# A change to a kernel

A Trainium2 kernel in raw Bass. Each change is traced through the code before it is run; then its result is given, and at the end why.

## The inputs

From the reference program:

~~~python
kernel_name = 'mk_gnn_preln_d1_gnn_r64_1d5726'
~~~

The reference program's inputs, by name, type and shape:

~~~text
x: float32 [50000, 128]
src: int32 [25000]
dst: int32 [25000]
edge_attr_42: float32 [25000, 42]
edge_weight: float32 [25000]
node_vec: float32 [50000]
L0_gnn_w_rel1: float32 [10, 128, 128]
L0_gnn_root1: float32 [128, 128]
L0_gnn_b1: float32 [128]
L0_gnn_w_rel2: float32 [10, 128, 128]
L0_gnn_root2: float32 [128, 128]
L0_gnn_b2: float32 [128]
~~~

## The kernel

This version passes the check below. Parts that the changes do not touch are left out, as marked.

~~~python
import concourse.bass as bass
from concourse import mybir
from contextlib import ExitStack, nullcontext
F32, I32, U8 = mybir.dt.float32, mybir.dt.int32, mybir.dt.uint8
ALU, ACT, AX = mybir.AluOpType, mybir.ActivationFunctionType, mybir.AxisListType
P = 128
N, C, E, R = 50000, 128, 25000, 10
ATTR, REL0 = 42, 16
EPS = 1e-5
K = 8
HT = K // 2
HC = HT * C
GROUP = K * P
J = -(-E // P)
TAIL_P, TAIL_J = E // J, E % J
JH = J // 2
NG = -(-N // GROUP)
OVER = (NG * GROUP - N) // K
USED = (E + R * (P - 1)) // P
TILES = -(-USED // K) * K
EG = TILES // K
LAST = USED - (EG - 1) * K
SLOTS = TILES * P
HR = TILES // 2
SPARE = 2 * GROUP
KEY = 1 << 16
PADKEY = R * KEY
TROWS = -(-(SLOTS + 2) // P) * P
SKIP = 1 << 20
LATE = 3
assert J % 2 == 0 and JH < TAIL_J and (NG * GROUP - N) % K == 0 and NG % 4 == 1 and EG % 2 == 0 and 2 * (EG - 2) == NG - 1 and HR <= P
def wait(eng, sem, value):
    if not (isinstance(value, int) and value <= 0):
        eng.wait_ge(sem, value)
def alone(eng, ticks):
    eng.sem_inc(ticks, 1)
class Own:
    def __init__(self, eng, sem):
        self.eng, self.sem, self.base, self.n = eng, sem, 0, 0
    def done(self, ins):
        ins.then_inc(self.sem, 1)
        self.n += 1
        self.eng.wait_ge(self.sem, self.base + self.n)
    def mark(self, ins):
        ins.then_inc(self.sem, 1)
        self.n += 1
        return self.n
    def until(self, n):
        self.eng.wait_ge(self.sem, self.base + n)
    def enter(self, i, per):
        self.start = self.base + self.n if self.n or isinstance(self.base, int) else self.start
        self.base, self.per, self.n = self.start + i * per, per, 0
    def leave(self, times):
        assert self.n == self.per, (self.n, self.per)
        self.base, self.n = self.start + times * self.per, 0
def build(nc, x, src, dst, attr, w_rel1, root1, b1, w_rel2, root2, b2, out):
    ctx = ExitStack()
    with ctx:
        def sb(name, shape, dt=F32):
            return ctx.enter_context(nc.sbuf_tensor(name, shape, dt))
        def sem(name):
            return ctx.enter_context(nc.semaphore(name))
        def dram(name, shape, dt=F32):
            return nc.dram_tensor(name, shape, dt, kind="Internal").ap()
# ... lines 65 to 72 left out
        msg2 = sb("msg2", [P, TILES, C])
        scratch = msg2[:, :, :].rearrange("p t c -> p (t c)")
        at = [0]
        def carve(n, dt=F32):
            at[0] += n
            assert at[0] <= TILES * C
            v = scratch[:, at[0] - n:at[0]]
            return v if dt is F32 else v.bitcast(dt)
# ... lines 81 to 95 left out
        def halves(dt=F32):
            return carve(2 * P, dt).rearrange("p (h i) -> p h i", h=2)
# ... lines 98 to 107 left out
        rel_c, power, flag = carve(TILES), carve(TILES), carve(TILES)
        flag_f, packed, packed_f = carve(EG), carve(TILES), carve(TILES // HT)
        shift4, full, full_f, full_n = carve(TILES), carve(LAST), carve(1), carve(1)
        rec_first = carve(2 * K * 2).rearrange("p (k c) -> p k c", c=2)
        rec_last = carve(K * 2).rearrange("p (k c) -> p k c", c=2)
        key_first, key_last = rec_first[:, :, 1], rec_last[:, :, 1]
        low_i, low, low_rel_i, low_rel = carve(2 * K, I32), carve(2 * K), carve(2 * K, I32), carve(2 * K)
        high_i, high, open_end, meet = carve(K, I32), carve(K), carve(K), carve(1)
        top = carve(1)
        below, over = (carve(2 * K * K).rearrange("p (t u) -> p t u", t=K) for _ in range(2))
        same_b = carve(2 * P // 4, U8).rearrange("p (h i) -> p h i", h=2)
        src_all, aim_all = sb("src_all", [P, TILES + 2 * K], I32), sb("aim_all", [P, TILES], I32)
        rc_all = sb("rc_all", [P, TILES])
        rels = sb("rels", [1, TILES // HT], I32)
        starts = sb("starts", [1, EG + 3], I32)
        mask = sb("mask", [P, EG, GROUP], U8)
        g_idx, s_idx = sb("g_idx", [P, 2, K], I32), sb("s_idx", [P, 2, K], I32)
        eg, eh = sb("eg", [P, 2, K, C]), sb("eh", [P, 2, K, C])
        ehT = eh[:, :, :, :].rearrange("p a k c -> p a (k c)")
        sums = sb("sums", [P, 2, GROUP])
        msg = sb("msg", [P, 2, K, C])
        dx = sb("dx", [P, K, C])[:, :, :]
        x_ring = [dx, msg[:, 0], eg[:, 0], eg[:, 1]]
        dh = sb("dh", [P, 2, K, C])
        dT = sb("dT", [P, 2, GROUP])
        do = sb("do", [P, 2, K, C])
        d_st = e_st = sb("d_st", [P, K, 6])
        d_mv, e_mv = sb("d_mv", [P, 2, K, 2]), sb("e_mv", [P, 2, K, 2])
        d_neg, d_sd, d_rs = sb("d_neg", [P, 2, K]), sb("d_sd", [P, 2, K]), sb("d_rs", [P, 2, K])
        e_neg, e_sd, e_rs = sb("e_neg", [P, 2, K]), sb("e_sd", [P, 2, K]), sb("e_rs", [P, 2, K])
        ps = [ctx.enter_context(nc.psum_tensor(f"bank{n}", [P, HC], F32)) for n in range(8)]
        Td, Te, Md, Me = ps[0:2], ps[2:4], ps[4:6], ps[6:8]
        S = {}
        for name in ("rec_out attr_in attr_in2 ids_in consts_in made pads_set filled spare_zero rec_ready offs sorted "
                     "last_in p1_done cur_in m_in keys_in tops_t tops_in tops_b src_T metaT mask_out meta x_kept d2_x "
                     "d1_mean d1_std d1_relu d1_T d1_hT d1_M d1_evac "
                     "next e1_mean e1_std e1_par e1_relu e1_T e1_scan e1_M e1_evac "
                     "d2_T d2_hT d2_M d2_evac e2_relu e2_T e2_scan e2_M e2_evac staged "
                     "dve_own pool_own dve_ticks pool_ticks").split():
            S[name] = sem(name)
        S["d1_in"] = [sem(f"d1_in{n}") for n in range(4)]
        for name in "d1_stored e1_in mask_in e1_add d2_p d2_stored e2_in e2_add".split():
            S[name] = [sem(f"{name}{n}") for n in range(2)]
        block = ctx.enter_context(nc.Block())
        def rows(a, g):
            base = g * GROUP if not isinstance(g, int) else min(g * GROUP, N - GROUP)
            return a[bass.ds(base, GROUP), :].rearrange("(p k) c -> p (k c)", k=K)
        def flat(t, par):
            return t[:, par, :, :].rearrange("p k c -> p (k c)")
        def kept(j):
            return msg2[:, bass.ds(j * K, K), :]
        def shifted(by):
            return [table[by + h * HR * P:by + (h + 1) * HR * P, :].rearrange("(t i) c -> t (i c)", i=P)
                    for h in range(2)]
        @block.sync
        def _(sp):
            whole = TAIL_P // 16 * 16
            def load_edges(a, t, j0, j1, done):
                v = a[0:TAIL_P * J].rearrange("(p j) a -> p j a", j=J)[:, j0:j1].rearrange("p j a -> p (j a)")
                for p in (slice(0, whole), slice(whole, TAIL_P)):
                    sp.dma_start(t[p, j0:j1].rearrange("p j a -> p (j a)"), v[p]).then_inc(S[done], 16)
                tail = a[TAIL_P * J + j0:min(TAIL_P * J + j1, E)].rearrange("(p j) a -> p (j a)", p=1)
                sp.dma_start(t[TAIL_P:TAIL_P + 1, j0:min(j1, TAIL_J)].rearrange("p j a -> p (j a)"),
                             tail).then_inc(S[done], 16)
# ... lines 172 to 188 left out
            def load1(g, q):
                wait(sp, S["d1_relu"], 2 * g - 6)
                sp.dma_start(x_ring[q].rearrange("p k c -> p (k c)"), rows(x, g)).then_inc(S["d1_in"][q], 16)
            def own_rows(g):
                return slice(OVER if isinstance(g, int) and g == NG - 1 else 0, P)
            def store1(g, par):
                sp.wait_ge(S["d1_evac"], 2 * g + 2)
                sp.dma_start(rows(pre1, g)[own_rows(g)],
                             flat(do, par)[own_rows(g)]).then_inc(S["d1_stored"][par], 16)
            def quad1(i, more=4):
                for q in range(4):
                    if q < more:
                        load1(4 * i + 4 + q, q)
                    store1(4 * i + q, q % 2)
            for q in range(4):
                load1(q, q)
            quad1(0)
            with sp.Fori(1, NG // 4 - 1) as i:
                quad1(i)
            quad1(NG // 4 - 1, more=1)
            store1(NG - 1, 0)
            sp.wait_ge(S["rec_out"], 16 * J)
            for t, by in ((cur, 1), (prev, 0), (nxt, 2)):
                for h, v in enumerate(shifted(by)):
                    sp.dma_start(t[0:HR, h].rearrange("p i c -> p (i c)"), v).then_inc(S["cur_in" if by == 1 else "m_in"], 16)
            tile_recs = table[1:1 + SLOTS, :].rearrange("(t i) c -> t i c", i=P)
            for t, i, before in ((rec_first[0:EG, K:2 * K], 0, 0), (rec_first[1:EG, 0:K], 0, 1),
                                 (rec_last[0:EG], P - 1, 0)):
                v = tile_recs[0:(EG - before) * K, i, :].rearrange("(e k) c -> e k c", k=K)
                sp.dma_start(t, v).then_inc(S["keys_in"], 16)
            sp.wait_ge(S["meta"], 1)
            for h in range(2):
                sp.dma_start(mask_d[h * HR:(h + 1) * HR, :], same_b[0:HR, h, :]).then_inc(S["mask_out"], 16)
            sp.wait_ge(S["mask_out"], 32)
            def masks1(i):
                for par in range(2):
                    e = 2 * i + par
                    wait(sp, S["e1_scan"], 2 * e - 2)
                    v = mask_d[bass.ds(e * K, K), :].rearrange("t i -> (t i)").partition_broadcast(P)
                    sp.dma_start(mask[:, bass.ds(e, 1), :].rearrange("p e i -> p (e i)"),
                                 v).then_inc(S["mask_in"][par], 16)
            def load_x(j):
                sp.dma_start(dx.rearrange("p k c -> p (k c)"), rows(x, 2 * j)).then_inc(S["d2_x"], 16)
            def keep_x(j, g):
                sp.dma_start(kept(j).rearrange("p k c -> p (k c)"), rows(x, g)).then_inc(S["x_kept"], 16)
            masks1(0)
            sp.wait_ge(S["meta"], 3)
            sp.wait_ge(S["spare_zero"], 32)
            with sp.Fori(1, EG // 2) as i:
                masks1(i)
                keep_x(2 * i - 2, 4 * i - 3)
                keep_x(2 * i - 1, 4 * i - 1)
            keep_x(EG - 1, NG - 1)
            load_x(0)
            sp.wait_ge(S["p1_done"], 1)
            def load_p(g, par):
                wait(sp, S["d2_T"], 2 * g - 2)
                sp.dma_start(flat(dh, par), rows(pre1, g)).then_inc(S["d2_p"][par], 16)
            def store2(g, par):
                sp.wait_ge(S["d2_evac"], 2 * g + 2)
                sp.dma_start(rows(out, g)[own_rows(g)],
                             flat(do, par)[own_rows(g)]).then_inc(S["d2_stored"][par], 16)
            def step2(j, more=True):
                load_p(2 * j + 2, 0)
                store2(2 * j, 0)
                if more:
                    load_x(j + 1)
                if more:
                    load_p(2 * j + 3, 1)
                store2(2 * j + 1, 1)
            for par in range(2):
                load_p(par, par)
            step2(0)
            with sp.Fori(1, EG - 3) as j:
                step2(j)
            step2(EG - 3, more=False)
            store2(NG - 1, 0)
            sp.wait_ge(S["d2_stored"][1], 16 * (NG // 2))
            sp.wait_ge(S["d2_stored"][0], 16 * (NG // 2 + 1))
        @block.gpsimd
        def _(pool):
            own = Own(pool, S["pool_own"])
            pool.memset(ident[:, :], 0.0)
            own.done(pool.memset(ones, 1.0))
            pool.affine_select(out=ident[:, :], in_=ident[:, :], compare_op=ALU.not_equal, fill=1.0,
                               base=0, pattern=[[-1, P]], channel_multiplier=1)
            pool.affine_select(out=tri, in_=ones, compare_op=ALU.is_gt, fill=0.0,
                               base=0, pattern=[[1, P]], channel_multiplier=-1)
            pool.iota(e_no, pattern=[[1, J]], base=0, channel_multiplier=J,
                      allow_small_or_imprecise_dtypes=True)
            pool.iota(r_no, pattern=[[1, R]], base=0, channel_multiplier=0,
                      allow_small_or_imprecise_dtypes=True)
            pool.iota(s_no[0:HR], pattern=[[HR * P, 2], [1, P]], base=0, channel_multiplier=P,
                      allow_small_or_imprecise_dtypes=True)
            pool.iota(s_i[0:HR], pattern=[[HR * P, 2], [1, P]], base=0,
                      channel_multiplier=P).then_inc(S["made"], 1)
            pool.wait_ge(S["filled"], 16)
            for h in range(2):
                pool.wait_ge(S["sorted"], h + 1)
                for j in range(h * JH, (h + 1) * JH):
                    pool.indirect_dma_start(
                        table, bass.IndirectOffsetOnAxis(ap=row_i[:, j:j + 1], axis=0), rec[:, j, :], None,
                        bounds_check=TROWS - 1, oob_is_err=False).then_inc(S["rec_out"], 16)
            def last_tiles():
                return pool.value_load(starts[0:1, EG:EG + 1], min_val=0, max_val=(1 << LAST) - 1)
            def group(e):
                return pool.If(last_tiles()) if isinstance(e, int) and e == EG - 1 else nullcontext()
            def each_tile(e, do):
                if not isinstance(e, int) or e < EG - 1:
                    for k in range(K):
                        do(k)
                    return
                full = last_tiles()
                for k in range(LAST):
                    with pool.If(full & (1 << k)):
                        do(k)
            def all_in(done, said=None):
                tiles = pool.value_load(starts[0:1, EG + 1:EG + 2], min_val=0, max_val=LAST)
                pool.wait_ge(done[1], tiles * 16 + 16 * K * (EG // 2 - 1))
                alone(pool, said or S["pool_ticks"])
            def gather(table_, e, i, par, before, done):
                def fetch(k):
                    pool.indirect_dma_start(
                        eg[:, par, k, :], None, table_,
                        bass.IndirectOffsetOnAxis(ap=g_idx[:, par, k:k + 1], axis=0)
                    ).then_inc(S[done][par], 16)
                with group(e):
                    pool.wait_ge(S["next"], e + before + 1)
                    alone(pool, S["pool_ticks"])
                    each_tile(e, fetch)
            def scatter_add(table_, e, i, par, done, ready, count):
                def add(k):
                    pool.indirect_dma_start(
                        table_, bass.IndirectOffsetOnAxis(ap=s_idx[:, par, k:k + 1], axis=0),
                        msg[:, par, k, :], None, compute_op=ALU.add).then_inc(S[done][par], 16)
                def all_earlier(k):
                    wait(pool, S[done][par], 16 * (K * i + k))
                    wait(pool, S[done][1 - par], 16 * K * (i + par))
                    alone(pool, S["pool_ticks"])
                def add_after(k):
                    with pool.If(bits & (1 << k)):
                        all_earlier(k)
                    add(k)
                with group(e):
# ... lines 333 to 337 left out
                    with pool.Else():
                        each_tile(e, add)
            def pair1(i, more=True):
                for par in range(2):
                    if more:
                        gather(x, 2 * i + par + 2, i, par, 0, "e1_in")
                    if isinstance(i, int) and i == 0 and par == 0:
                        pool.wait_ge(S["meta"], 2)
                        pool.wait_ge(S["spare_zero"], 32)
                        pool.wait_ge(S["d1_stored"][0], 16 * (NG // 2 + 1))
                        pool.wait_ge(S["d1_stored"][1], 16 * (NG // 2))
                    e = 2 * i + par
                    scatter_add(pre1, e, i, par, "e1_add", "e1_evac", 2 * e + 2)
# ... lines 351 to 358 left out
            pair1(EG // 2 - 1, more=False)
            pool.wait_ge(S["e1_add"][0], 16 * K * EG // 2)
            all_in(S["e1_add"], S["p1_done"])
            def gathers2(i):
                for par in range(2):
                    gather(pre1, 2 * i + par, i, par, EG, "e2_in")
# ... lines 365 to 369 left out
            def stored2(groups):
                pool.wait_ge(S["d2_stored"][0], 16 * ((groups + 1) // 2))
                pool.wait_ge(S["d2_stored"][1], 16 * (groups // 2))
                alone(pool, S["pool_ticks"])
            def adds2(i):
                for par in range(2):
                    e = 2 * i + par
                    scatter_add(out, e, i, par, "e2_add", "staged", e + 1)
                    if isinstance(e, int) and e == 0:
                        stored2(NG)
# ... lines 380 to 385 left out
            adds2(EG // 2 - 1)
            pool.wait_ge(S["e2_add"][0], 16 * K * EG // 2)
            all_in(S["e2_add"])
        @block.vector
        def _(dve):
            own = Own(dve, S["dve_own"])
            V = nc.vector
# ... lines 393 to 405 left out
            for h, arrived in enumerate(("attr_in", "attr_in2")):
                j = slice(h * JH, (h + 1) * JH)
                dve.wait_ge(S[arrived], 48)
                scores = attr_s[:, j, REL0:REL0 + R]
                own.done(V.tensor_reduce(best[:, j], scores, axis=AX.X, op=ALU.max))
                own.done(V.tensor_tensor(cand[:, j], scores, best[:, j].unsqueeze(2).to_broadcast([P, JH, R]),
                                         ALU.is_equal))
# ... lines 413 to 432 left out
            own.done(V.tensor_tensor_scan(n_sum, ones[:, 0:R], n_f, 0.0, ALU.mult, ALU.add))
            own.done(V.tensor_tensor(n_sum, n_sum, n_f, ALU.subtract))
            own.done(V.scalar_tensor_tensor(shift, n_sum, float(P), both[:, 0:R], ALU.mult, ALU.add))
            for h in range(2):
                j = slice(h * JH, (h + 1) * JH)
                for r in range(R):
                    one = V.scalar_tensor_tensor(rank[:, r, j], rank[:, r, j], shift[:, r:r + 1], hot[:, r, j],
                                                 ALU.add, ALU.mult)
                own.done(one)
                own.done(V.tensor_reduce(row_f[:, j], rank[:, :, j].rearrange("p r j -> p j r"), axis=AX.X,
                                         op=ALU.add))
                own.done(V.scalar_tensor_tensor(row_f[:, j], void[:, j], float(SKIP), row_f[:, j],
                                                ALU.mult, ALU.add))
                V.tensor_copy(row_i[:, j], row_f[:, j]).then_inc(S["sorted"], 1)
            def stats(t, st):
                for k in range(K):
                    ins = V.bn_stats(st[:, k, :], t[:, k, :])
                return ins
            def moments(st, mv):
                for k in range(K):
                    ins = V.bn_aggr(mv[:, k, :], st[:, k, :])
                return ins
            def negate1(g, par):
                wait(dve, S["d1_relu"], 2 * g - 2)
                V.tensor_scalar(d_neg[:, par, :], d_mv[:, par, :, 0], -1.0, None,
                                ALU.mult).then_inc(S["d1_mean"], 1)
            def back1(g, par, h):
                dve.wait_ge(S["d1_M"], 2 * g + h + 1)
                rs = d_rs[:, par, HT * h:HT * h + HT].unsqueeze(2).to_broadcast([P, HT, C])
                V.tensor_tensor(do[:, par, HT * h:HT * h + HT, :], Md[h][:, :].rearrange("p (k c) -> p k c", c=C),
                                rs, ALU.mult).then_inc(S["d1_evac"], 1)
            def step1(i, q, ahead=2):
                g, par, q2 = 4 * i + q, q % 2, (q + 2) % 4
                if ahead == 2:
                    dve.wait_ge(S["d1_in"][q2], 16 * (i + 1 + (q + 2) // 4))
                    seen = own.mark(stats(x_ring[q2], d_st))
                if ahead:
                    dve.wait_ge(S["d1_std"], g + 2)
                    wait(dve, S["d1_evac"], 2 * g)
                    scaled = own.mark(V.reciprocal(d_rs[:, 1 - par, :], d_sd[:, 1 - par, :]))
                if ahead == 2:
                    own.until(seen)
                    alone(dve, S["dve_ticks"])
                    seen = own.mark(moments(d_st, d_mv[:, par]))
                wait(dve, S["d1_stored"][par], 16 * (2 * i + q // 2))
                back1(g, par, 0)
                if ahead == 2:
                    own.until(seen)
                    negate1(g + 2, par)
                back1(g, par, 1)
            for g in range(2):
                dve.wait_ge(S["d1_in"][g], 16)
                own.done(stats(x_ring[g], d_st))
                own.done(moments(d_st, d_mv[:, g]))
                negate1(g, g)
            dve.wait_ge(S["d1_std"], 1)
            own.done(V.reciprocal(d_rs[:, 0, :], d_sd[:, 0, :]))
            for q in range(4):
                step1(0, q)
            with dve.Fori(1, NG // 4 - 1) as i:
                own.enter(i - 1, 12)
                for q in range(4):
                    step1(i, q)
            own.leave(NG // 4 - 2)
            for q in range(4):
                step1(NG // 4 - 1, q, ahead=2 if q < 3 else 1)
            step1(NG // 4, 0, ahead=0)
            def first_indices():
                for par in range(2):
                    V.tensor_copy(g_idx[:, par, :], src_all[:, par * K:par * K + K]).then_inc(S["next"], 1)
            def measure(e, i, par):
                if isinstance(e, int) and e == EG - 1:
                    dve.wait_ge(S["last_in"], 1)
                else:
                    dve.wait_ge(S["e1_in"][par], 16 * K * (i + 1))
                wait(dve, S["e1_relu"], 2 * e - 2)
                own.done(stats(eg[:, par], e_st))
                alone(dve, S["dve_ticks"])
                moments(e_st, e_mv[:, par]).then_inc(S["e1_mean"], 1)
            def scales(e, par):
                dve.wait_ge(S["e1_std"], e + 1)
                own.done(V.reciprocal(e_rs[:, par, :], e_sd[:, par, :]))
                V.scalar_tensor_tensor(e_neg[:, par, :], e_mv[:, par, :, 0], -1.0, e_rs[:, par, :],
                                       ALU.mult, ALU.mult).then_inc(S["e1_par"], 1)
            V.memset(key_first[0:1, 0:K], float(15 * KEY))
            V.memset(flag[0:1, 0:1], 0.0)
            for k in range(K):
                V.memset(power[0:1].rearrange("p (g k) -> p g k", k=K)[:, :, k], float(1 << k))
                V.memset(shift4[0:1].rearrange("p (g k) -> p g k", k=K)[:, :, k], float(16 ** (k % HT)))
            dve.wait_ge(S["src_T"], 1)
            own.done(V.tensor_copy(src_all[:, 0:TILES], Md[0][:, 0:TILES]))
            first_indices()
            V.tensor_copy(src_all[:, TILES:], src_all[:, 0:2 * K])
            dve.wait_ge(S["cur_in"], 32)
            dve.wait_ge(S["m_in"], 64)
            key = cur[0:HR, :, :, 1]
            r = slice(0, HR)
# ... lines 530 to 533 left out
            own.done(V.tensor_scalar(node_i[r], s_i[r], SPARE - 1, None, ALU.bitwise_and))
            V.tensor_copy(same_b[r], same[r]).then_inc(S["meta"], 1)
            V.tensor_tensor(last[r], last[r], first[r], ALU.mult)
            V.tensor_copy(spare[r], node_i[r])
# ... lines 538 to 544 left out
            g = slice(0, EG)
            dve.wait_ge(S["keys_in"], 48)
            V.tensor_copy(low_i[g], key_first[g])
            V.tensor_scalar(open_end[g], key_last[g], float(PADKEY), None, ALU.is_equal)
# ... lines 549 to 567 left out
            for h in range(2):
                ins = V.tensor_tensor_scan(begun[r, h], first[r, h], first[r, h], 0.0, ALU.max, ALU.max)
            ins.then_inc(S["tops_in"], 1)
            own.done(V.tensor_tensor(node[r], node[r], spare[r], ALU.subtract))
            own.done(V.tensor_tensor(node[r], node[r], last[r], ALU.mult))
            own.done(V.tensor_tensor(aim[r], node[r], spare[r], ALU.add))
            V.memset(tops[0:1, 0:1], 0.0)
            dve.wait_ge(S["tops_t"], 1)
            V.tensor_copy(tops[0:1, 1:TILES + 1], Td[0][0:1, 0:TILES])
            V.tensor_scalar(full[0:1], Td[1][0:1, (EG - 1) * K:USED], float(R), None, ALU.is_lt)
            own.done(V.tensor_scalar(rel_c[0:1], Td[1][0:1, 0:TILES], float(R - 1), None, ALU.min))
            V.tensor_tensor_scan(top_sum[0:1], tops[0:1], tops[0:1], 0.0, ALU.max,
                                 ALU.max).then_inc(S["tops_in"], 1)
            V.tensor_reduce(full_n[0:1], full[0:1], axis=AX.X, op=ALU.add)
            own.done(V.tensor_tensor(flag[0:1, 1:TILES], rel_c[0:1, 1:TILES], rel_c[0:1, 0:TILES - 1],
# ... lines 583 to 597 left out
            measure(0, 0, 0)
            dve.wait_ge(S["tops_b"], 1)
            own.done(V.tensor_copy(carry[r], Te[0][r, 0:2]))
            own.done(V.tensor_tensor(begun[r], begun[r], carry[r].unsqueeze(2).to_broadcast([HR, 2, P]), ALU.max))
            V.scalar_tensor_tensor(count[r], s_no[r], 1.0, begun[r], ALU.add, ALU.subtract).then_inc(S["tops_in"], 1)
            scales(0, 0)
            dve.wait_ge(S["metaT"], 1)
            V.tensor_copy(aim_all[:, :], Td[0][:, 0:TILES]).then_inc(S["meta"], 1)
            V.reciprocal(rc_all[:, :], Te[1][:, 0:TILES]).then_inc(S["meta"], 1)
            def scan(e, i, par, L):
                marks = mask[:, bass.ds(e, 1), :].rearrange("p e i -> p (e i)")
                for h in range(2):
                    dve.wait_ge(S["e1_T" if L == "e1" else "e2_relu"], 2 * e + h + 1)
                    rows_T = Te[h][:, :] if L == "e1" else ehT[:, par, h * HC:(h + 1) * HC]
                    if L == "e1":
                        dve.wait_ge(S["mask_in"][par], 16 * (i + 1))
                    wait(dve, S[L + "_M"], 2 * e + h - 3)
                    wait(dve, S[L + "_scan"], 2 * e + h)
                    before = sums[:, par, HC - 1:HC] if h else sums[:, 1 - par, GROUP - 1:GROUP]
                    if h == 0 and isinstance(e, int) and e == 0:
                        before = 0.0
                    V.tensor_tensor_scan(sums[:, par, h * HC:(h + 1) * HC], marks[:, h * HC:(h + 1) * HC],
                                         rows_T, before, ALU.mult, ALU.add).then_inc(S[L + "_scan"], 1)
                V.tensor_copy(g_idx[:, par, :], src_all[:, bass.ds(K * e + 2 * K, K)]).then_inc(S["next"], 1)
            def over_count(e, h, to, L):
                dve.wait_ge(S[L + "_M"], 2 * e + h + 1)
                rc = rc_all[:, bass.ds(K * e + HT * h, HT)].unsqueeze(2).to_broadcast([P, HT, C])
                V.tensor_tensor(to, Me[h][:, :].rearrange("p (k c) -> p k c", c=C), rc,
                                ALU.mult).then_inc(S[L + "_evac"], 1)
            def edges1(i):
                for par in range(2):
                    e = 2 * i + par
                    if not isinstance(e, int) or e > 0:
                        measure(e, i, par)
                        scales(e, par)
                    scan(e, i, par, "e1")
                    wait(dve, S["e1_add"][par], 16 * K * i)
                    V.tensor_copy(s_idx[:, par, :], aim_all[:, bass.ds(K * e, K)])
                    for h in range(2):
                        over_count(e, h, msg[:, par, HT * h:HT * h + HT, :], "e1")
            edges1(0)
            with dve.Fori(1, EG // 2 - 1) as i:
                own.enter(i - 1, 4)
                edges1(i)
            own.leave(EG // 2 - 2)
            edges1(EG // 2 - 1)
            def residual(j, x_in, par):
                wait(dve, S["d2_stored"][par], 16 * j)
                own.done(V.tensor_tensor(do[:, par, :, :], x_in,
                                         b2b[:, :].unsqueeze(1).to_broadcast([P, K, C]), ALU.add))
            def back2(g, par):
                for h in range(2):
                    dve.wait_ge(S["d2_M"], 2 * g + h + 1)
                    o = flat(do, par)[:, h * HC:(h + 1) * HC]
                    V.tensor_tensor(o, Md[h][:, :], o, ALU.add).then_inc(S["d2_evac"], 1)
            def edge_out(e):
                for h in range(2):
                    over_count(e, h, msg2[:, bass.ds(K * e + HT * h, HT), :], "e2")
            def step2(j, i, epar):
                dve.wait_ge(S["d2_x"], 16 * (j + 1))
                residual(j, dx, 0)
                scan(j, i, epar, "e2")
                back2(2 * j, 0)
                residual(j, kept(j), 1)
                edge_out(j)
                back2(2 * j + 1, 1)
            def stage(i):
                for par in range(2):
                    wait(dve, S["e2_add"][par], 16 * K * i)
                    V.tensor_copy(s_idx[:, par, :], aim_all[:, bass.ds((2 * i + par) * K, K)])
                    V.tensor_copy(msg[:, par, :, :], msg2[:, bass.ds((2 * i + par) * K, K), :]).then_inc(S["staged"], 1)
            dve.wait_ge(S["x_kept"], 16 * (NG // 2 + 1))
            step2(0, 0, 0)
            step2(1, 0, 1)
            dve.wait_ge(S["p1_done"], 1)
            dve.wait_ge(S["e2_evac"], 4)
            stage(0)
            with dve.Fori(1, (EG - 2) // 2) as i:
                own.enter(i - 1, 4)
                step2(2 * i, i, 0)
                step2(2 * i + 1, i, 1)
            own.leave((EG - 2) // 2 - 1)
            residual(NG // 2, kept(EG - 1), 0)
            back2(NG - 1, 0)
            scan(EG - 2, EG // 2 - 1, 0, "e2")
            edge_out(EG - 2)
            scan(EG - 1, EG // 2 - 1, 1, "e2")
            edge_out(EG - 1)
            dve.wait_ge(S["e2_evac"], 2 * EG)
            with dve.Fori(1, EG // 2) as i:
                stage(i)
        @block.scalar
        def _(act):
            A = nc.scalar
            def deviations(g, par):
                act.wait_ge(S["d1_mean"], g + 1)
                A.activation(d_sd[:, par, :], d_mv[:, par, :, 1], ACT.Sqrt, bias=eps[:, :]).then_inc(S["d1_std"], 1)
                wait(act, S["d1_T"], 2 * g - 2)
            def centred(g, par, q, h):
                for k in range(HT * h, HT * h + HT):
                    ins = A.activation(dh[:, par, k, :], x_ring[q][:, k, :], ACT.Relu, bias=d_neg[:, par, k:k + 1])
                ins.then_inc(S["d1_relu"], 1)
            def back(L, g, par):
                for h in range(2):
                    act.wait_ge(S[L + "_T"], 2 * g + h + 1)
                    wait(act, S[L + "_M"], 2 * g + h - 3)
                    to = dT[:, par, h * HC:(h + 1) * HC]
                    if L == "d1":
                        ins = A.activation(to, Td[h][:, :], ACT.Copy)
                    else:
                        ins = A.activation(to, Td[h][:, :], ACT.Relu, bias=b1c[:, :])
                    ins.then_inc(S[L + "_hT"], 1)
            def quad1(i):
                for q in range(4):
                    g, par, q1 = 4 * i + q, q % 2, (q + 1) % 4
                    deviations(g + 1, 1 - par)
                    centred(g + 1, 1 - par, q1, 0)
                    back("d1", g, par)
                    centred(g + 1, 1 - par, q1, 1)
            deviations(0, 0)
            centred(0, 0, 0, 0)
            centred(0, 0, 0, 1)
            quad1(0)
            with act.Fori(1, NG // 4) as i:
                quad1(i)
            back("d1", NG - 1, 0)
            def edges1(i):
                for par in range(2):
                    e = 2 * i + par
                    act.wait_ge(S["e1_mean"], e + 1)
                    A.activation(e_sd[:, par, :], e_mv[:, par, :, 1], ACT.Sqrt, bias=eps[:, :]).then_inc(S["e1_std"], 1)
                    act.wait_ge(S["e1_par"], e + 1)
                    wait(act, S["e1_T"], 2 * e - 2)
                    for h in range(2):
                        for k in range(HT * h, HT * h + HT):
                            ins = A.activation(eh[:, par, k, :], eg[:, par, k, :], ACT.Relu,
                                               bias=e_neg[:, par, k:k + 1], scale=e_rs[:, par, k:k + 1])
                        ins.then_inc(S["e1_relu"], 1)
            edges1(0)
            with act.Fori(1, EG // 2) as i:
                edges1(i)
            def edge2(e, par):
                for h in range(2):
                    act.wait_ge(S["e2_T"], 2 * e + h + 1)
                    wait(act, S["e2_scan"], 2 * e + h - 3)
                    A.activation(ehT[:, par, h * HC:(h + 1) * HC], Te[h][:, :], ACT.Relu,
                                 bias=b1c[:, :]).then_inc(S["e2_relu"], 1)
            def step2(j, epar):
                edge2(j, epar)
                back("d2", 2 * j + 1, 1)
                back("d2", 2 * j + 2, 0)
            act.wait_ge(S["d1_M"], 2 * NG)
            act.wait_ge(S["e1_T"], 2 * EG)
            back("d2", 0, 0)
            step2(0, 0)
            step2(1, 1)
            with act.Fori(1, (EG - 2) // 2) as i:
                step2(2 * i, 0)
                step2(2 * i + 1, 1)
            edge2(EG - 2, 0)
            edge2(EG - 1, 1)
        @block.tensor
        def _(pe):
            T = nc.tensor
            def turn(t, par, h, bank):
                for k in range(HT):
                    ins = T.transpose(bank[:, k * P:(k + 1) * P], t[:, par, HT * h + k, :], ident[:, :])
                return ins
            def dense_T(L, g, par, i):
                for h in range(2):
                    if L == "d1":
                        pe.wait_ge(S["d1_relu"], 2 * g + h + 1)
                    else:
                        pe.wait_ge(S["d2_p"][par], 16 * (i + 1))
                    wait(pe, S[L + "_hT"], 2 * g + h - 1)
                    turn(dh, par, h, Td[h]).then_inc(S[L + "_T"], 1)
            def dense_M(L, g, par, root):
                for h in range(2):
                    pe.wait_ge(S[L + "_hT"], 2 * g + h + 1)
                    wait(pe, S[L + "_evac"], 2 * g + h - 1)
                    for k in range(HT):
                        ins = T.matmul(Md[h][:, k * C:(k + 1) * C], dT[:, par, (HT * h + k) * P:(HT * h + k + 1) * P],
                                       root[:, :], start=True, stop=True)
                    ins.then_inc(S[L + "_M"], 1)
            def edge_T(L, e, par, i):
                for h in range(2):
                    if L == "e1":
                        pe.wait_ge(S["e1_relu"], 2 * e + h + 1)
                        wait(pe, S["e1_scan"], 2 * e + h - 1)
                        turn(eh, par, h, Te[h]).then_inc(S["e1_T"], 1)
                    else:
                        if isinstance(e, int) and e == EG - 1:
                            pe.wait_ge(S["last_in"], 2)
                        else:
                            pe.wait_ge(S["e2_in"][par], 16 * K * (i + 1))
                        wait(pe, S["e2_relu"], 2 * e + h - 1)
                        turn(eg, par, h, Te[h]).then_inc(S["e2_T"], 1)
            def edge_rels(e):
                return [pe.value_load(rels[0:1, bass.ds(2 * e + h, 1)], min_val=0, max_val=16 ** HT - 1)
                        for h in range(2)]
            def edge_M(L, e, par, w, rel):
                for h in range(2):
                    pe.wait_ge(S[L + "_scan"], 2 * e + h + 1)
                    wait(pe, S[L + "_evac"], 2 * e + h - 1)
                    for k in range(HT):
                        col = ((rel[h] >> (4 * k)) & 15) * C + w
                        ins = T.matmul(Me[h][:, k * C:(k + 1) * C], sums[:, par, (HT * h + k) * P:(HT * h + k + 1) * P],
                                       w_all[:, bass.ds(col, C)], start=True, stop=True)
                    ins.then_inc(S[L + "_M"], 1)
            pe.wait_ge(S["made"], 1)
            pe.wait_ge(S["rec_ready"], 1)
            T.matmul(Me[0][:, 0:R], tri, n_f, start=True, stop=True)
            T.matmul(Me[0][:, R:2 * R], ones, n_f, start=True, stop=True).then_inc(S["offs"], 1)
            pe.wait_ge(S["consts_in"], 96)
            def pair1(i):
                dense_M("d1", 2 * i, 0, r1)
                dense_T("d1", 2 * i + 1, 1, i)
                dense_M("d1", 2 * i + 1, 1, r1)
                dense_T("d1", 2 * i + 2, 0, i)
# ... lines 817 to 820 left out
            dense_M("d1", NG - 1, 0, r1)
            pe.wait_ge(S["d1_evac"], 2 * NG)
            pe.wait_ge(S["cur_in"], 32)
            for h in range(2):
                ins = T.transpose(Md[0][:, h * HR:(h + 1) * HR], cur[0:HR, h, :, 0], ident[0:HR, 0:HR])
            ins.then_inc(S["src_T"], 1)
            pe.wait_ge(S["d1_hT"], 2 * NG)
            pe.wait_ge(S["tops_in"], 1)
            for h in range(2):
                T.transpose(Td[0][0:1, h * HR:(h + 1) * HR], begun[0:HR, h, P - 1:P], ident[0:HR, 0:HR])
            for h in range(2):
                T.transpose(Td[1][0:1, h * HR:(h + 1) * HR], rel_rf[0:HR, h:h + 1], ident[0:HR, 0:HR])
            ins = T.transpose(Td[1][0:1, TILES:TILES + EG], meet[0:EG], ident[0:EG, 0:EG])
            ins.then_inc(S["tops_t"], 1)
            pe.wait_ge(S["tops_in"], 2)
            for h in range(2):
                ins = T.transpose(Te[0][0:HR, h:h + 1], top_sum[0:1, h * HR:(h + 1) * HR], ident[0:1, 0:1])
            ins.then_inc(S["tops_b"], 1)
            pe.wait_ge(S["tops_in"], 3)
            for h in range(2):
                for bank, a in ((Td[0], aim[0:HR, h, :]), (Te[1], count[0:HR, h, :])):
                    ins = T.transpose(bank[:, h * HR:(h + 1) * HR], a, ident[0:HR, 0:HR])
            ins.then_inc(S["metaT"], 1)
            pe.wait_ge(S["meta"], 3)
            def edges1(i):
                for par in range(2):
                    rel = edge_rels(2 * i + par)
                    edge_T("e1", 2 * i + par, par, i)
                    edge_M("e1", 2 * i + par, par, 0, rel)
            edges1(0)
            with pe.Fori(1, EG // 2) as i:
                edges1(i)
            def step2(j, i, epar):
                rel = edge_rels(j)
                edge_T("e2", j, epar, i)
                dense_M("d2", 2 * j, 0, r2)
                dense_T("d2", 2 * j + 1, 1, j)
                edge_M("e2", j, epar, R * C, rel)
                dense_M("d2", 2 * j + 1, 1, r2)
                dense_T("d2", 2 * j + 2, 0, j + 1)
# ... lines 861 to 871 left out
_NAMES = {"x": "x", "src": "src", "dst": "dst", "attr": "edge_attr_42",
          "w_rel1": "L0_gnn_w_rel1", "root1": "L0_gnn_root1", "b1": "L0_gnn_b1",
          "w_rel2": "L0_gnn_w_rel2", "root2": "L0_gnn_root2", "b2": "L0_gnn_b2"}
def kernel(**inputs):
# ... lines 876 to 880 left out
    for short, name in _NAMES.items():
# ... lines 882 to 885 left out
        args.append(nc.dram_tensor(f"in_{short}", a.shape, mybir.dt.from_np(a.dtype), kind="ExternalInput").ap())
    args.append(nc.dram_tensor("out_rows", (N + SPARE, C), F32, kind="ExternalOutput").ap())
# ... lines 888 to 891 left out
~~~

## The check

Each version is built for the chip and then run in the instruction-level simulator with its race detector on. The run must end, and the outputs must be finite and agree with the reference within bounds. A version can fail by a data race, a semaphore race, a deadlock, NaN or inf, wrong values, a read of memory that it has not written, or a refusal by the build. The simulator fills memory that was never written with NaN and refuses most reads of bytes that still belong to an earlier tile.

## Change 1, to the kernel above

~~~diff
--- before.py
+++ after.py
@@ -127,6 +127,7 @@
         sums = sb("sums", [P, 2, GROUP])
         msg = sb("msg", [P, 2, K, C])
         dx = sb("dx", [P, K, C])[:, :, :]
+        x_even = [dx, msg[:, 1]]
         x_ring = [dx, msg[:, 0], eg[:, 0], eg[:, 1]]
         dh = sb("dh", [P, 2, K, C])
         dT = sb("dT", [P, 2, GROUP])
@@ -139,14 +140,14 @@
         Td, Te, Md, Me = ps[0:2], ps[2:4], ps[4:6], ps[6:8]
         S = {}
         for name in ("rec_out attr_in attr_in2 ids_in consts_in made pads_set filled spare_zero rec_ready offs sorted "
-                     "last_in p1_done cur_in m_in keys_in tops_t tops_in tops_b src_T metaT mask_out meta x_kept d2_x "
-                     "d1_mean d1_std d1_relu d1_T d1_hT d1_M d1_evac "
+                     "last_in p1_done cur_in m_in keys_in tops_t tops_in tops_b src_T metaT mask_out meta x_kept "
+                     "d1_mean d1_std d1_relu d1_last d1_T d1_hT d1_M d1_evac "
                      "next e1_mean e1_std e1_par e1_relu e1_T e1_scan e1_M e1_evac "
                      "d2_T d2_hT d2_M d2_evac e2_relu e2_T e2_scan e2_M e2_evac staged "
                      "dve_own pool_own dve_ticks pool_ticks").split():
             S[name] = sem(name)
         S["d1_in"] = [sem(f"d1_in{n}") for n in range(4)]
-        for name in "d1_stored e1_in mask_in e1_add d2_p d2_stored e2_in e2_add".split():
+        for name in "d1_stored e1_in mask_in e1_add d2_p d2_x d2_stored e2_in e2_add".split():
             S[name] = [sem(f"{name}{n}") for n in range(2)]
         block = ctx.enter_context(nc.Block())
         def rows(a, g):
@@ -227,8 +228,9 @@
                     v = mask_d[bass.ds(e * K, K), :].rearrange("t i -> (t i)").partition_broadcast(P)
                     sp.dma_start(mask[:, bass.ds(e, 1), :].rearrange("p e i -> p (e i)"),
                                  v).then_inc(S["mask_in"][par], 16)
-            def load_x(j):
-                sp.dma_start(dx.rearrange("p k c -> p (k c)"), rows(x, 2 * j)).then_inc(S["d2_x"], 16)
+            def load_x(j, epar):
+                sp.dma_start(x_even[epar].rearrange("p k c -> p (k c)"),
+                             rows(x, 2 * j)).then_inc(S["d2_x"][epar], 16)
             def keep_x(j, g):
                 sp.dma_start(kept(j).rearrange("p k c -> p (k c)"), rows(x, g)).then_inc(S["x_kept"], 16)
             masks1(0)
@@ -239,7 +241,7 @@
                 keep_x(2 * i - 2, 4 * i - 3)
                 keep_x(2 * i - 1, 4 * i - 1)
             keep_x(EG - 1, NG - 1)
-            load_x(0)
+            load_x(0, 0)
             sp.wait_ge(S["p1_done"], 1)
             def load_p(g, par):
                 wait(sp, S["d2_T"], 2 * g - 2)
@@ -248,20 +250,24 @@
                 sp.wait_ge(S["d2_evac"], 2 * g + 2)
                 sp.dma_start(rows(out, g)[own_rows(g)],
                              flat(do, par)[own_rows(g)]).then_inc(S["d2_stored"][par], 16)
-            def step2(j, more=True):
+            def step2(j, epar, more_p=True, more_x=True):
                 load_p(2 * j + 2, 0)
                 store2(2 * j, 0)
-                if more:
-                    load_x(j + 1)
-                if more:
+                if more_x:
+                    load_x(j + 2, epar)
+                if more_p:
                     load_p(2 * j + 3, 1)
                 store2(2 * j + 1, 1)
             for par in range(2):
                 load_p(par, par)
-            step2(0)
-            with sp.Fori(1, EG - 3) as j:
-                step2(j)
-            step2(EG - 3, more=False)
+            load_x(1, 1)
+            step2(0, 0)
+            step2(1, 1)
+            with sp.Fori(1, (EG - 2) // 2 - 1) as i:
+                step2(2 * i, 0)
+                step2(2 * i + 1, 1)
+            step2(EG - 4, 0, more_x=False)
+            step2(EG - 3, 1, more_x=False, more_p=False)
             store2(NG - 1, 0)
             sp.wait_ge(S["d2_stored"][1], 16 * (NG // 2))
             sp.wait_ge(S["d2_stored"][0], 16 * (NG // 2 + 1))
@@ -452,6 +458,10 @@
                 for k in range(K):
                     ins = V.bn_aggr(mv[:, k, :], st[:, k, :])
                 return ins
+            def centred(g, par, q):
+                wait(dve, S["d1_T"], 2 * g - 2)
+                V.tensor_scalar(dh[:, par, K - 1, :], x_ring[q][:, K - 1, :], d_mv[:, par, K - 1, 0:1], 0.0,
+                                ALU.subtract, ALU.max).then_inc(S["d1_last"], 1)
             def negate1(g, par):
                 wait(dve, S["d1_relu"], 2 * g - 2)
                 V.tensor_scalar(d_neg[:, par, :], d_mv[:, par, :, 0], -1.0, None,
@@ -478,12 +488,14 @@
                 back1(g, par, 0)
                 if ahead == 2:
                     own.until(seen)
+                    centred(g + 2, par, q2)
                     negate1(g + 2, par)
                 back1(g, par, 1)
             for g in range(2):
                 dve.wait_ge(S["d1_in"][g], 16)
                 own.done(stats(x_ring[g], d_st))
                 own.done(moments(d_st, d_mv[:, g]))
+                centred(g, g, g)
                 negate1(g, g)
             dve.wait_ge(S["d1_std"], 1)
             own.done(V.reciprocal(d_rs[:, 0, :], d_sd[:, 0, :]))
@@ -654,24 +666,23 @@
                 for h in range(2):
                     over_count(e, h, msg2[:, bass.ds(K * e + HT * h, HT), :], "e2")
             def step2(j, i, epar):
-                dve.wait_ge(S["d2_x"], 16 * (j + 1))
-                residual(j, dx, 0)
+                dve.wait_ge(S["d2_x"][epar], 16 * (i + 1))
+                residual(j, x_even[epar], 0)
                 scan(j, i, epar, "e2")
                 back2(2 * j, 0)
                 residual(j, kept(j), 1)
                 edge_out(j)
                 back2(2 * j + 1, 1)
-            def stage(i):
-                for par in range(2):
-                    wait(dve, S["e2_add"][par], 16 * K * i)
-                    V.tensor_copy(s_idx[:, par, :], aim_all[:, bass.ds((2 * i + par) * K, K)])
-                    V.tensor_copy(msg[:, par, :, :], msg2[:, bass.ds((2 * i + par) * K, K), :]).then_inc(S["staged"], 1)
+            def stage(e, i, par):
+                wait(dve, S["e2_add"][par], 16 * K * i)
+                V.tensor_copy(s_idx[:, par, :], aim_all[:, bass.ds(e * K, K)])
+                V.tensor_copy(msg[:, par, :, :], msg2[:, bass.ds(e * K, K), :]).then_inc(S["staged"], 1)
             dve.wait_ge(S["x_kept"], 16 * (NG // 2 + 1))
             step2(0, 0, 0)
             step2(1, 0, 1)
             dve.wait_ge(S["p1_done"], 1)
             dve.wait_ge(S["e2_evac"], 4)
-            stage(0)
+            stage(0, 0, 0)
             with dve.Fori(1, (EG - 2) // 2) as i:
                 own.enter(i - 1, 4)
                 step2(2 * i, i, 0)
@@ -679,13 +690,15 @@
             own.leave((EG - 2) // 2 - 1)
             residual(NG // 2, kept(EG - 1), 0)
             back2(NG - 1, 0)
+            stage(1, 0, 1)
             scan(EG - 2, EG // 2 - 1, 0, "e2")
             edge_out(EG - 2)
             scan(EG - 1, EG // 2 - 1, 1, "e2")
             edge_out(EG - 1)
             dve.wait_ge(S["e2_evac"], 2 * EG)
             with dve.Fori(1, EG // 2) as i:
-                stage(i)
+                for par in range(2):
+                    stage(2 * i + par, i, par)
         @block.scalar
         def _(act):
             A = nc.scalar
@@ -694,7 +707,7 @@
                 A.activation(d_sd[:, par, :], d_mv[:, par, :, 1], ACT.Sqrt, bias=eps[:, :]).then_inc(S["d1_std"], 1)
                 wait(act, S["d1_T"], 2 * g - 2)
             def centred(g, par, q, h):
-                for k in range(HT * h, HT * h + HT):
+                for k in range(HT * h, HT * h + HT - h):
                     ins = A.activation(dh[:, par, k, :], x_ring[q][:, k, :], ACT.Relu, bias=d_neg[:, par, k:k + 1])
                 ins.then_inc(S["d1_relu"], 1)
             def back(L, g, par):
@@ -767,6 +780,8 @@
                 for h in range(2):
                     if L == "d1":
                         pe.wait_ge(S["d1_relu"], 2 * g + h + 1)
+                        if h:
+                            pe.wait_ge(S["d1_last"], g + 1)
                     else:
                         pe.wait_ge(S["d2_p"][par], 16 * (i + 1))
                     wait(pe, S[L + "_hT"], 2 * g + h - 1)
~~~

### Trace

1. The hunks, in order.
 - `x_even = [dx, msg[:, 1]]` is a new name over existing SBUF.
 - Semaphores: `d1_last` is added, and `d2_x` becomes a pair.
 - SP `load_x(j, epar)` targets `x_even[epar]` and counts on `d2_x[epar]`.
 - SP `load_x(0, 0)`; `step2` loads x two steps ahead; its loop is unrolled by two, with `load_x(1, 1)` after `p1_done`.
 - DVE `centred` writes `dh[:, par, K - 1, :]` from `x_ring[q]` and `d_mv`. It is called in `step1` and the prologue, before `negate1`.
 - DVE layer 2 `step2` reads `x_even[epar]`; `stage` handles one group; `stage(1, 0, 1)` moves to after `back2(NG - 1, 0)`.
 - ACT `centred` runs one tile fewer in half 1.
 - PE `dense_T` waits on `d1_last` for half 1.

2. Constants: USED = 26270 // 128 = 205, TILES = 208, EG = 26, LAST = 5, NG = 49. The printed semaphore list now makes 56 single semaphores, 4 of `d1_in` and 9 pairs: 78, under the 256 on the core that the Trainium skill's overview gives, of which some are reserved. No tensor is added, so no space sum is needed.

3. Who fills `msg[:, 1]` as `x_even[1]`, and is it free by then? In layer 1 DVE writes it in `over_count` for odd e, and the pool's scatter DMAs read it. The first `load_x(1, 1)` follows `sp.wait_ge(S["p1_done"], 1)`. That tick comes from `all_in(S["e1_add"], S["p1_done"])`, which waits for the full `e1_add[1]` count, after a wait on `e1_add[0]`. All odd scatters have landed by then. `x_ring` uses `msg[:, 0]`, not `msg[:, 1]`.

4. SP trips. Loads of x: j = 0 and 1 up front; step 0 loads 2, step 1 loads 3. `sp.Fori(1, 11)` runs i = 1..10, steps 2..21, loading 4..23. Step 22 (EG-4) and step 23 (EG-3) load no x. Even loads number 12 (0..22) and odd loads 12 (1..23).
 For p, step j loads 2j+2 and 2j+3: step 22 loads 46 and 47, and step 23 loads 48 only through `more_p=False`. Groups 0..48 are each loaded once.

5. Does DVE's count match? `dve.wait_ge(S["d2_x"][epar], 16 * (i + 1))`: j=0 and 1 ask 16 of each, j=12 (i=6) asks 112 of `d2_x[0]` (the seventh even load), j=23 (i=11) asks 192 of `d2_x[1]` (the twelfth odd load). The DMA page warns that two DMAs in flight on one semaphore can mix their counts. `load_x(j + 2, epar)` follows `store2(2 * j, 0)`, which waits `d2_evac` >= 4j+2. That tick is made by `back2(2j, 0)`, after `residual(j, x_even[epar], 0)` waited for the earlier load. One load is in flight per semaphore, and the same chain orders the overwrite after the read.

6. Could load and compute now block each other? DVE step 1 needs `load_x(1, 1)`, which SP issues after `p1_done`, before any layer 2 store wait. `p1_done` depends on layer 1 work only: DVE's `edges1` precedes `step2(0, 0, 0)`. For j=2, the load is issued when `d2_evac` reaches 2, from DVE step 0. No cycle arises.

7. `stage(1, 0, 1)` writes `msg[:, 1]` and `s_idx[:, 1]`. The last reader of x there is `residual(23, x_even[1], 0)`, closed by `own.done`; layer 1's scatters are closed by DVE's own `p1_done` wait. Its source, `msg2` for e=1, was written by `edge_out(1)`, and `dve.wait_ge(S["e2_evac"], 4)` covers both halves of e=0 and e=1. `wait(dve, S["e2_add"][1], 0)` is skipped.
 `staged` becomes 1 at `stage(0, 0, 0)`, 2 here, then 3, 4 and so on in the final loop, matching `e + 1`.

8. Does the late stage stall the pool for ever? Part of the pool's layer 2 order is left out, but `adds2` is printed: after the scatter of e=0 comes `stored2(NG)`, before the scatter of e=1. That wait needs the store of group 48, hence `back2(NG - 1, 0)` on DVE, and `stage(1, 0, 1)` is the instruction group right after it. The scatter of e=1 already stood behind that point, so its `staged` >= 2 adds no cycle; even a gather of 24 or 25 queued behind it would not, since the stage precedes `scan(EG - 2, ...)`. The final loop then stages e=2, 3 and onward as before.

9. Now the new DVE `centred`. Operand check: fp32 SBUF in and out, [P,128], pointer scalar `d_mv[:, par, K - 1, 0:1]` of [P,1] and an immediate 0.0. The Vector page allows a [P,1] scalar or an immediate; all starts are at partition 0. The value is max(x - mean, 0), equal to ACT's Relu(x + (-mean)).
 The page also warns that a same-engine read after write needs a semaphore: `own.until(seen)` (or `own.done` in the prologue) waits on `moments` first. `own` counts stay at three per step, 12 per trip, as `own.enter(i - 1, 12)` asks.

10. Coverage of tile 7: ACT runs k 0..3 for h=0, and `range(4, 7)` for h=1. DVE writes k=7. The prologue covers g=0 and 1; `step1` with ahead 2 covers g+2, from 2 to 48 (g=46 is the last such step). That makes 49 increments. `x_ring[q2]` with q2 = (q+2)%4 is the slot of g+2, already waited for by `stats`.

11. Does PE see tile 7, and does DVE overwrite it too soon? PE waits `d1_last` >= g+1 for h=1, the only half reading k=7. The rewrite waits `d1_T` >= 2g-2, both halves of group g-2. For g=2 that is 2; for g=26 it is 50; for g=48 it is 94.

12. Could DVE's `d1_T` wait lock with PE's `d1_last` wait? In step g, `centred(g+2)` follows `back1(g, par, 0)`, which already waited `d1_M` >= 2g+1. In `pair1`, `dense_M` of g follows `dense_T` of g, and the skill has matmuls complete in program order, so `d1_T` >= 2g+2 already holds. In return, PE's half 1 of g already depended on `negate1(g)` through `d1_relu`, and `centred(g)` sits just before it. No new edge closes a loop.

13. Is `x_ring[q]` reloaded while DVE still reads k=7? `load1(g, q)` waits only `d1_relu` >= 2g-6, an ACT count. ACT reaches it for group g-4 after `act.wait_ge(S["d1_mean"], ...)`, met by `negate1(g-4)`. DVE is strict FIFO, and `centred(g-4)` precedes `negate1(g-4)`; the tick on only the last of eight `bn_stats` rests on the same completion order. The reload is ordered after the read through ACT. With `centred` behind `negate1` this chain would be missing.

14. `d_mv[:, par]` overwritten by `moments(g+2)`: `d1_std` >= g+2 is waited first, which came through `d1_mean` >= g+2, made by `negate1(g+1)`, later than `centred(g)`. Ordered. In layer 2 SP refills `dh` only after `p1_done`; that follows all `d1_stored`, so every layer 1 transpose is past.

15. Weighing: no count, index or order breaks. The riskiest access is DVE's read of `x_ring` tile 7 against SP's reload, closed by `centred` preceding `negate1`, whose `d1_mean` gates ACT's `d1_relu`. Next is `msg[:, 1]` as an x buffer, closed by `p1_done` and by `stage(1, 0, 1)` standing after the last residual. The left-out pool lines leave a little doubt. The forecast is a pass.

Verdict before the run: it passes the check (chance of passing: 88 in 100).

### Result

The version failed with a data race.

~~~text
RaceCondition: Single-core race (core 0)
WRITE(msg) without proper synchronization with prior op WRITE(msg) which is DVE instruction #1815, but this WRITE is only synchronized with DVE instructions through #1792. The current op is SDMA packets on HWDGE queue of SP (qSPDynamicHW) engines 0,1,2,3,4,5,6,7,8,9,10,11,12,13,14,15 (#184 on engine 0).
Prior Instruction I-5027 : DVE TensorTensor wait:S[e1_M]>=51 out=[dt.float32@msg_set+1024:[[2048, 128], [1, 512]]] in=[dt.float32@bank6_set:[[512, 128], [1, 512]], dt.float32@rc_all_set+200:[[208, 128], [1, 4], [0, 128]]] op=AluOpType.mult  update:S[e1_evac]++1
Current Instruction I-328 :  SP DMACopy out=[dt.float32@msg_set+1024:[[2048, 128], [1, 1024]]] in=[dt.float32@in_x_set+262144:[[1024, 128], [1, 1024]]] queue=qSPDynamicHW mode=Copy oob_is_err=True cce_op=AluOpType.bypass single_packet=False ant_dge_precooked=True  update:S[d2_x1]+=16
~~~

## Trying a fix

The message puts SP's x load into `msg[:, 1]` (+1024) against DVE #1815, waiting `e1_M` >= 51: `over_count(25, 0, ...)`. Counting back 23 printed DVE instructions (scatter-index copy, index copy, two scans, two in `scales`, 16 in `measure`, one over) gives #1792 as group 24's second `over_count`. `p1_done` therefore covers group 24 only. The pool enters group 25 under `pool.If(last_tiles())`; with no full tile it likely never waits for `e1_evac` 52, and `all_in` asks only for the earlier groups' odd adds. The added SP line `load_x(1, 1)` relies on that tick. A repair must order it after both halves of group 25. `e1_evac` reaches 52 whatever the data, so a wait before this first load suffices; later odd loads follow it.

~~~diff
--- before.py
+++ after.py
@@ -261,4 +261,5 @@
             for par in range(2):
                 load_p(par, par)
+            sp.wait_ge(S["e1_evac"], 2 * EG)
             load_x(1, 1)
             step2(0, 0)
~~~

The count 52 is the final value of `e1_evac`, made by DVE's second `over_count` of group 25, so both writes of `msg[:, 1]` precede the load. `p1_done` still covers the scatter reads. DVE finishes `edges1` without needing a later SP instruction, so no cycle arises, and no semaphore or tile is added. The remaining risk is a fault hidden further into layer 2, mainly around the late `stage(1, 0, 1)` and the left-out pool lines; both look ordered. Chance of passing: 91 in 100.

The patched version passed the check.

The pass confirms that ordering the first odd x load behind `e1_evac` 52 removes the race; the patched version was not run on a chip. It cures the fault. A wait before the pool signals `p1_done` would also do, but would hold back `load_p` too. "covers group 24 only" should read through group 24. Where the pool's `e1_evac` wait stands was guessed, because those lines are left out, and no printed value shows that the run had no full tile in group 25. The message itself shows only that SP was ordered behind DVE through #1792.

## Why change 1 failed

A tick proves a producer finished only if it follows the producer's own last write on every path; the overview page calls unsynced concurrent access a real hazard. Before the change, no DMA in the printed lines wrote `msg[:, 1]`: DVE alone did. A chip is exposed too: a late DVE write would replace x before `residual`. Not run.

The trace in hindsight. Step 3 went wrong in its inference from scatters to DVE's writes. The count is full for the scatters that are issued, but `all_in` asks 1536 on `e1_add[1]` plus 16 per used tile of e=25: 1616 with all LAST = 5 tiles, and only 1536 at `min_val=0`.

The step never asked whether the producer runs when the consumer is skipped. Setting `tiles` to 0, beside the unconditional `edges1(EG // 2 - 1)` on DVE, would have shown that `p1_done` can fire with `e1_evac` still at 50.

Step 15 repeated the error by closing `msg[:, 1]` with `p1_done`. Step 7's reuse of `msg[:, 1]` by `stage(1, 0, 1)` holds against the layer 1 writes, since DVE's `own.done` waits in `residual` come between. The patched version's pass also bears out the forecast for the rest of the change: the counts of steps 2, 5 and 10 hold.

To carry over. When a DMA is given a buffer that a compute engine used before, check that the wait covers that engine's last write itself; a completion count of its consumers proves nothing for a group whose consumer sits under a data-dependent `If` that the producer does not share.
